# A change to a kernel

A Trainium2 kernel in raw Bass. Each change is traced through the code before it is run; then its result is given, and at the end why.

## The inputs

From the reference program:

~~~python
kernel_name = 'mk_gnn_resnorm_d2_gnn_r8_fe63a2'
~~~

The reference program's inputs, by name, type and shape:

~~~text
x: float32 [12500, 160]
src: int32 [200000]
dst: int32 [200000]
edge_attr_16: float32 [200000, 16]
edge_attr_4: float32 [200000, 4]
edge_attr_8: float32 [200000, 8]
node_vec1: float32 [12500, 1]
L0_gnn_Wsc0: float32 [64, 64]
L0_gnn_Wsc1: float32 [32, 32]
L0_gnn_Wl1_0: float32 [64, 64]
L0_gnn_Wl1_1: float32 [32, 32]
L0_gnn_Wfc1: float32 [8, 64]
L0_gnn_Wfc2: float32 [64, 64]
L0_gnn_Wfc3: float32 [64, 192]
L0_gnn_Wl2_s: float32 [96, 64]
L0_gnn_Wl2_v: float32 [96, 32]
L0_gnn_Wa: float32 [96, 1]
L1_gnn_W_sc0: float32 [64, 64]
L1_gnn_W_sc1: float32 [32, 32]
L1_gnn_W_l1_0: float32 [64, 64]
L1_gnn_W_l1_1: float32 [32, 32]
L1_gnn_fc_W1: float32 [16, 64]
L1_gnn_fc_W2: float32 [64, 192]
L1_gnn_W_l2_0: float32 [96, 64]
L1_gnn_W_l2_1: float32 [96, 32]
~~~

## The kernel

This version passes the check below. Parts that the changes do not touch are left out, as marked.

~~~python
from contextlib import ExitStack
import concourse.bass as bass
from concourse import mybir
F32 = mybir.dt.float32
I32 = mybir.dt.int32
ALU = mybir.AluOpType
ACT = mybir.ActivationFunctionType
AXX = mybir.AxisListType.X
P = 128
N_NODES, N_EDGES = 12500, 200000
MS, MV = 64, 32
DV, D = 3 * MV, 3 * MV + MS
DX = D - P
TILES = 8
PAIRS = TILES // 2
SLOTS = P // TILES
GROUP = TILES * P
GROUPS = -(-N_EDGES // GROUP)
UNROLL = 4
HID = GROUP // 2
WN = 2 * MS + 2 * MV
PN = 2 * P
NT = -(-N_NODES // P)
CH = 7
CHUNKS = NT // CH
QUAD = 4
# ... lines 27 to 32 stand in the diff
NI = 3 * TILES + 1
NB = 5
EA_ROWS = 32
EPS = 1e-5
PREP = 6
DOTS = 3
SPAN_STEPS = 15
PAIR = 2
BLOCKS = NT // PAIR
READY = UNROLL + 2
LATE = 2
COS, SIN = 0.9238795325112867, 0.3826834323650898
assert GROUPS % UNROLL == 0 and NT % CH == 0 and CHUNKS % 2 == 0
assert NT % PAIR == 0 and GROUPS // UNROLL == BLOCKS
# ... lines 47 to 54 left out
W_END = W_ZB + ZW
C_SLOT, C_PMOD, C_TRASH, C_PART, C_LOWER = 0, P, P + 1, P + 2, P + 3
C_IDENT = C_LOWER + P
C_MASK = C_IDENT + P
C_END = C_MASK + 3
class Layer:
    def __init__(self, n, ea, attrs):
        self.n, self.ea, self.attrs = n, ea, attrs
        self.deep = n == 0
# ... lines 64 to 66 left out
        self.own_scale = 1.0 if n == 0 else SIN
class G:
    def __init__(self, j, c):
        self.j, self.c, self.b = j, c, c % UNROLL
    def plus(self, c):
        return G(self.j, self.c + c)
    def times(self, k, plus):
        return self.c * k + plus if self.j is None else self.j * (UNROLL * k) + (self.c * k + plus)
    def slot_count(self, per):
        q = self.c // UNROLL * per + per
        return q if self.j is None else self.j * per + q
    def has(self, lo):
# ... lines 79 to 84 stand in the diff
    with eng.Fori(peeled, GROUPS // UNROLL - 1) as j:
        for c in range(UNROLL):
            body(G(j, c))
    for c in range(GROUPS - UNROLL, GROUPS):
        body(G(None, c))
class Block:
    def __init__(self, i, slot=0, banks=(6, 6, 6)):
        self.i, self.slot, self.banks = i, slot, banks
        self.loads = 1 if slot else i + 1
    def at(self):
        return bass.ds(self.i, 1)
    def tile(self, j):
# ... lines 97 to 101 left out
    def reused(self):
        return self.slot == 0 and (not isinstance(self.i, int) or self.i > 0)
TAIL = (Block(BLOCKS - 2, 1, (5, 4, 7)), Block(BLOCKS - 1, 2, (3, 0, 1)))
def block_at(g, lag, c):
    if g.c % UNROLL != c:
        return None
    if g.j is not None:
        return Block(g.j - lag)
    i = g.c // UNROLL - lag
    return Block(i) if 0 <= i < BLOCKS - 2 else None
def all_blocks(eng, body):
    body(Block(0))
    with eng.Fori(1, BLOCKS) as i:
# ... lines 115 to 132 left out
    after = next_chunk(i, b)
# ... lines 134 to 136 left out
def turns(deep):
    order = ["l1", "h1"] + (["l2", "h2"] if deep else []) + ["gy", "gd1", "gd2"]
    for q in range(PAIRS):
# ... lines 140 to 144 left out
def build(nc, dram):
    layers = [Layer(0, dram["ea8"], 8), Layer(1, dram["ea16"], 16)]
    f_dram = [nc.dram_tensor(f"f{l}", (P * NT, D), F32).ap() for l in range(2)]
    acc_dram = [nc.dram_tensor(f"acc{l}", (ROWS, ZW), F32).ap() for l in range(2)]
    x_in = dram["x"].rearrange("(p k) n -> p k n", k=NT)
    f0_v = f_dram[0].rearrange("(p k) n -> p k n", k=NT)
    base0_dram = nc.dram_tensor("base0", (P * NT, D), F32).ap()
# ... lines 152 to 154 left out
    def block_rows(blocks, blk):
        return blocks[blk.at()].rearrange("a p j n -> (a p) j n")
    acc_b = [blocks_of(a[0:P * NT, :]) for a in acc_dram]
    base0_b, f1_b, out_b = blocks_of(base0_dram), blocks_of(f_dram[1]), blocks_of(dram["out"])
    with ExitStack() as ctx:
# ... lines 160 to 163 left out
        bank = [ctx.enter_context(nc.psum_tensor(f"bank{i}", [P, 512], F32)) for i in range(8)]
        aggA_ps = [bank[0], bank[2]]
        aggB_ps, hid_ps, z_ps = bank[1], bank[5], bank[7]
# ... lines 167 to 170 left out
        base = sb("base", [P, NT, D])
# ... lines 172 to 175 left out
        ysb = sb("ysb", [P, UNROLL, TILES, 4])
        ea = sb("ea", [P, UNROLL, HID])
        bases = sb("bases", [P, GROUPS + 1], I32)
        h1 = sb("h1", [P, HID])
        h2 = sb("h2", [P, 2, HID])
        gath = sb("gath", [P, UNROLL, TILES, D])
        gy = sb("gy", [P, TILES, DV])
        dots = sb("dots", [P, 2, TILES, MV])
        prod = sb("prod", [P, 2, 2, PN])
        sel = sb("sel", [P, 2, TILES, NB, SLOTS])
        rel = sb("rel", [P, TILES])
        slot_col = sb("slot_col", [P, 1])
        place = sb("place", [P, UNROLL, P])
        carry = sb("carry", [P, UNROLL, P])
        zA1, zA2, zB = (sb(n, [P, P]) for n in ("zA1", "zA2", "zB"))
        zrow = sb("zrow", [P, ZW])
        zsum = sb("zsum", [P, UNROLL, ZW])
# ... lines 193 to 200 left out
        zeros = sb("zeros", [P, 3 * ZW])
        xT1 = sb("xT1", [P, 2, CH, P])
        xT2 = sb("xT2", [P, 2, QUADS, P])
        rows_in = sb("rows_in", [P, 2, CH, ZW])
# ... lines 205 to 216 left out
        own_in = xT1[:, :].rearrange("p a t n -> p (a t n)")[:, 0:3 * PAIR * D].rearrange("p (s j n) -> p s j n", s=3, j=PAIR)
        tail_t2 = xT1[:, :].rearrange("p a t n -> p (a t n)")[:, 3 * PAIR * D:3 * PAIR * D + 2 * PAIR * P].rearrange(
            "p (s j n) -> p s j n", s=2, j=PAIR)
        def mine(a, blk):
            return a[:, 0, PAIR * blk.slot:PAIR * blk.slot + PAIR]
        def turned1(blk):
            return xT2[:, blk.slot - 1] if blk.slot else tT1[:, :]
        def turned2(blk):
            return tail_t2[:, blk.slot - 1] if blk.slot else tT2[:, :]
# ... lines 226 to 228 left out
        span = gath[:, 0:2].rearrange("p a t n -> p (a t n)")[:, 0:GROUPS * TILES]
        dst_all = gath[:, 2:4].rearrange("p a t n -> p (a t n)")[:, 0:GROUPS * TILES].bitcast(I32)
        first_all = resid[:, :].rearrange("p a t n -> p (a t n)")[:, 0:GROUPS * TILES].bitcast(I32)
# ... lines 232 to 234 left out
        n0 = {n: sem(f"n0_{n}") for n in (
            "in0", "in1", "turned_in0", "turned_in1", "psum", "made", "quads", "base", "out0", "out1")}
        nb = [{n: sem(f"b{l}_{n}") for n in (
            "in0", "in1", "in2", "step", "variance", "rooted", "inverted", "shifted", "normed", "out")} for l in range(2)]
        for n in ("attr_in", "squared", "base_out", "gains", "transposed", "turned", "psum", "made", "base"):
            nb[0][n] = sem(f"b0_{n}")
        es = []
        for l in range(2):
            e = {n: sem(f"e{l}_{n}") for n in (
                "l1", "h1", "l2", "h2", "w", "prods", "scattered", "evac_b", "evac", "prep", "dots",
                "projected", "z", "combined", "zsum", "stored", "tick", "done",
                "turn", "g_gathered", "added", "acc_zeroed")}
            for n in ("loaded", "ea_in", "gathered"):
# ... lines 248 to 253 left out
            v = eng.value_load(flag[0:1, 0:1], min_val=0, max_val=1)
            with eng.If(v):
                fast(eng, L)
            with eng.Else():
                general(eng, L)
        def load_group(sp, L, at, b, loaded, ea_in):
            sp.dma_start(ints[:, b, :], dram["ints"][at].rearrange("a p n -> (a p) n")).then_inc(loaded, 16)
            sp.dma_start(ysb[:, b], dram["y"][at].rearrange("a p t c -> (a p) t c")).then_inc(loaded, 16)
            sp.dma_start(ea[0:2 * L.attrs, b, :], L.ea[at].rearrange("a r n -> (a r) n")).then_inc(ea_in, 16)
        def load_attr_b(sp):
            sp.dma_start(attr_b[:, :].rearrange("p (i j) -> p i j", j=PAIR),
                         dram["attr"].rearrange("p k -> (p k)").rearrange("(i p j) -> p i j", p=P, j=PAIR)).then_inc(
                             nb[0]["attr_in"], 16)
# ... lines 267 to 282 stand in the diff
            def store(g):
                row = sp.value_load(bases[0:1, g.at()], min_val=0, max_val=N_NODES)
                sp.wait_ge(e["zsum"], g.times(1, 1))
                sp.sem_inc(e["tick"], 1)
                if g.has(-1):
                    sp.wait_ge(e["stored"], g.times(16, 0))
                    sp.sem_inc(e["tick"], 1)
                sp.dma_start(acc_dram[L.n][bass.ds(row, P), :], zsum[:, g.b, :]).then_inc(e["stored"], 16)
            def body(g):
                b = g.b
                if g.has(-UNROLL):
                    sp.wait_ge(e["prods"], g.times(PAIRS, -PAIRS * (UNROLL - 1)))
                    sp.sem_inc(e["tick"], 1)
                load_group(sp, L, g.at(), b, e["loaded"][b], e["ea_in"][b])
                if L.deep and g.j is None and g.c == UNROLL:
                    load_attr_b(sp)
                    sp.wait_ge(n0["base"], CHUNKS)
                if L.deep and g.j is None and UNROLL <= g.c < UNROLL + CHUNKS // 2:
                    store_base(sp, 2 * (g.c - UNROLL))
                    store_base(sp, 2 * (g.c - UNROLL) + 1)
                if g.j is not None or g.c >= STORE_LAG:
                    store(g.plus(-STORE_LAG))
                blk = block_at(g, LATE, 3)
                if blk:
                    load_block(sp, L.n, blk)
            for c in range((LATE + 1) * UNROLL):
                body(G(None, c))
# ... lines 310 to 320 stand in the diff
            if L.deep:
                load_attr_b(sp)
                sp.wait_ge(n0["base"], CHUNKS)
                for k in range(CHUNKS):
                    store_base(sp, k)
            for r in range(0, ROWS, 3 * P):
                sp.dma_start(acc_dram[L.n][r:r + 3 * P, :].rearrange("(p k) n -> p (k n)", k=3),
                             zeros[:, :]).then_inc(e["acc_zeroed"], 16)
            sp.sem_inc(e["turn"], 1)
            with sp.Fori(0, GROUPS) as i:
                sp.wait_ge(e["turn"], i * n + 1)
                sp.sem_inc(e["tick"], 1)
                load_group(sp, L, bass.ds(i, 1), 0, e["loaded"][0], e["loaded"][0])
            sp.wait_ge(e["turn"], GROUPS * n + 1)
            all_blocks(sp, lambda blk: load_block(sp, L.n, blk))
        @block.sync
        def _(sp):
            sp.dma_start(wt[0][:, 0:W_H1], dram["w0"][:, 0:W_H1]).then_inc(s["weights_in0"], 16)
            def load0(i, b):
                if reused(i):
                    sp.wait_ge(n0["psum"], i * CH + (b - 1) * CH)
# ... lines 342 to 345 left out
                if reused(i):
                    sp.wait_ge(n0["base"], i + (b - 1))
# ... lines 348 to 359 left out
            for l in range(2):
                choose(sp, edge_sp, edge_sp_general, layers[l])
            sp.wait_ge(nb[1]["out"], 16 * BLOCKS)
        def gather_tile(g_out, idx, l, done):
            nc.gpsimd.indirect_dma_start(g_out, None, f_dram[l][:, :],
                                         bass.IndirectOffsetOnAxis(ap=idx, axis=0)).then_inc(done, 16)
        def edge_pool(pool, L):
            e = es[L.n]
            def body(g):
                b = g.b
                pool.wait_ge(e["loaded"][b], g.slot_count(32))
                pool.sem_inc(e["tick"], 1)
# ... lines 372 to 378 stand in the diff
            e = es[L.n]
            at, n = turns(L.deep)
            pool.wait_ge(e["acc_zeroed"], 16 * (ROWS // P // 3))
            with pool.Fori(0, GROUPS) as i:
                pool.wait_ge(e["loaded"][0], i * (32 + L.ea_counts) + (32 + L.ea_counts))
                pool.sem_inc(e["tick"], 1)
                for t in range(TILES):
                    gather_tile(gath[:, 0, t, :], ints[:, 0, t:t + 1], L.n, e["g_gathered"])
                for t in range(TILES):
                    pool.wait_ge(e["turn"], i * n + (1 + at[f"add{t}"]))
                    pool.sem_inc(e["tick"], 1)
                    nc.gpsimd.indirect_dma_start(
                        acc_dram[L.n][:, :], bass.IndirectOffsetOnAxis(ap=target[:, :], axis=0),
                        zsum[:, 0, :], None, compute_op=ALU.add).then_inc(e["added"], 16)
                    pool.wait_ge(e["added"], i * (16 * TILES) + 16 * (t + 1))
                    pool.sem_inc(e["turn"], 1)
        @block.gpsimd
        def _(pool):
            def base_rows(i, b):
                pool.wait_ge(n0[f"in{b}"], i * 8 + 16)
                pool.wait_ge(n0["made"], i * CH + (b + 1) * CH)
                pool.wait_ge(n0["quads"], i * QUADS + (b + 1) * QUADS)
                nc.gpsimd.tensor_tensor(base[:, chunk_cols(i, b), :], two[:, b, 1], xn[:, b], ALU.add).then_inc(n0["base"], 1)
# ... lines 402 to 406 left out
            pool.wait_ge(nb[0]["out"], 16 * BLOCKS)
            choose(pool, edge_pool, edge_pool_general, layers[1])
        def narrow(ps, c):
            return ps.rearrange("p (t c j) -> p t c j", c=4, j=SLOTS)[:, :, c, :]
        def broad(ps, c):
            return ps[:, c * P:(c + 1) * P]
        def evacuate_b(cols):
            for rows, c in ((slice(0, DV), 2), (slice(DV, P), 3)):
                last = nc.scalar.activation(by_tile(cols, zB[rows, :]), cols(aggB_ps[rows, :], c), ACT.Copy)
            return last
        def evacuate_a(cols, bank_a):
            lo, hi = slice(0, 64), slice(64, 128)
            for out, rows, c in ((zA1[lo, :], lo, 3), (zA1[hi, :], hi, 2), (zA2[lo, :], hi, 0), (zA2[hi, :], hi, 1)):
                last = nc.scalar.activation(by_tile(cols, out), cols(bank_a[rows, :], c), ACT.Copy)
            return last
        def by_tile(cols, out):
            return out.rearrange("p (t j) -> p t j", j=SLOTS) if cols is narrow else out
        def activate(L, out, ps, fan_in):
            return nc.scalar.activation(out, ps[:, :], L.func, scale=fan_in ** -0.5)
        def block_root(act, l, blk):
            n = nb[l]
            act.wait_ge(n["variance"], blk.i + 1)
            nc.scalar.activation(mine(std, blk), mine(std, blk), ACT.Sqrt).then_inc(n["rooted"], 1)
        def block_normalize(act, l, blk):
            n, out, rows = nb[l], mine(xn, blk), mine(resid, blk)
            if blk.reused():
                if l == 0:
                    act.wait_ge(n["base"], blk.i * PAIR)
# ... lines 435 to 437 left out
            for j in range(PAIR):
                col = PAIR * blk.slot + j
                last = nc.scalar.activation(out[:, j, :], rows[:, j, :], ACT.Identity,
                                            bias=shift[:, 0, col:col + 1], scale=rstd[:, 0, col:col + 1])
            last.then_inc(n["normed"], 1)
            if l == 1:
                act.wait_ge(n["normed"], blk.i + 1)
                act.sem_inc(s["tick"], 1)
                act.dma_start(block_rows(out_b, blk), out).then_inc(n["out"], 16)
        def block_turned(act, blk):
            n, ps = nb[0], bank[blk.banks[0]]
            act.wait_ge(n["transposed"], blk.i + 1)
            nc.scalar.activation(turned2(blk)[0:DX, :, :], ps[0:DX, 2 * P:4 * P].rearrange("p (j n) -> p j n", j=PAIR), ACT.Copy)
            nc.scalar.activation(turned1(blk), ps[:, 0:2 * P].rearrange("p (j n) -> p j n", j=PAIR),
                                 ACT.Copy).then_inc(n["turned"], 1)
        def block_scaled(act, blk, j):
# ... lines 454 to 460 stand in the diff
                act.sem_inc(s["tick"], 1)
                act.dma_start(block_rows(f1_b, blk), out).then_inc(n["out"], 16)
        def edge_act(act, L):
            e = es[L.n]
            def hidden1(g):
                act.wait_ge(e["l1"], g.times(1, 1))
                if L.deep:
                    if g.has(-1):
                        act.wait_ge(e["l2"], g.times(1, 0))
                    activate(L, h1[:, :], hid_ps, L.attrs).then_inc(e["h1"], 1)
                else:
                    if g.has(-2):
                        act.wait_ge(e["w"], g.times(PAIRS, -PAIRS))
                    activate(L, h2[:, g.b % 2, :], hid_ps, L.attrs).then_inc(e["h2"], 1)
            def hidden2(g):
                act.wait_ge(e["l2"], g.times(1, 1))
                if g.has(-2):
# ... lines 478 to 484 stand in the diff
                evacuate_a(narrow, aggA_ps[g.b % 2]).then_inc(e["evac"], 1)
            def zrows(g):
                act.wait_ge(e["projected"], g.times(1, 1))
                if g.has(-1):
                    act.wait_ge(e["combined"], g.times(1, 0))
                nc.scalar.activation(zrow[:, :], z_ps[:, 0:ZW], ACT.Copy).then_inc(e["z"], 1)
            def zsums(g):
                act.wait_ge(e["combined"], g.times(1, 1))
                if g.has(-UNROLL):
                    act.wait_ge(e["stored"], g.times(16, -16 * (UNROLL - 1)))
                nc.scalar.activation(zsum[:, g.b, :], z_ps[:, 0:ZW], ACT.Copy).then_inc(e["zsum"], 1)
            def body(g):
                if g.has(-1):
                    evac(g.plus(-1))
                if g.has(1):
                    hidden1(g.plus(1))
                if g.has(-1):
                    zrows(g.plus(-1))
                if g.has(1) and L.deep:
                    hidden2(g.plus(1))
                if g.has(-1):
                    zsums(g.plus(-1))
                if L.deep:
# ... lines 508 to 521 left out
            if L.deep:
                hidden2(G(None, 0))
            groups(act, body, LATE + 2)
            last, before = G(None, GROUPS - 1), Block(BLOCKS - 3)
            evac(last)
            if L.deep:
                block_turned(act, before)
            zrows(last)
            if L.deep:
                block_scaled(act, before, 0)
            zsums(last)
            if L.deep:
# ... lines 534 to 545 stand in the diff
            e = es[L.n]
            at, n = turns(L.deep)
            with act.Fori(0, GROUPS) as i:
                def turn(name):
                    act.wait_ge(e["turn"], i * n + (1 + at[name]))
                turn("h1")
                activate(L, h1[:, :] if L.deep else h2[:, 0, :], hid_ps, L.attrs).then_inc(e["turn"], 1)
                if L.deep:
                    turn("h2")
                    activate(L, h2[:, 0, :], hid_ps, MS).then_inc(e["turn"], 1)
                for t in range(TILES):
                    turn(f"evac{t}")
                    evacuate_b(broad)
                    evacuate_a(broad, aggA_ps[0]).then_inc(e["turn"], 1)
                    turn(f"z{t}")
                    nc.scalar.activation(zrow[:, :], z_ps[:, 0:ZW], ACT.Copy).then_inc(e["turn"], 1)
                    turn(f"zsum{t}")
                    nc.scalar.activation(zsum[:, 0, :], z_ps[:, 0:ZW], ACT.Copy).then_inc(e["turn"], 1)
            def one(blk):
                block_root(act, L.n, blk)
                block_normalize(act, L.n, blk)
                if L.deep:
# ... lines 568 to 571 left out
        def scaled_rows(act):
            def body(i, b):
                if reused(i):
                    act.wait_ge(n0[f"out{b}"], i * 8)
                    act.wait_ge(n0["base"], i + (b - 1))
                    act.sem_inc(s["tick"], 1)
                for j in range(CH):
                    tile = b * CH + j
                    act.wait_ge(n0["psum"], i * CH + (tile + 1))
                    nc.scalar.activation(two[:, b, :, j, DX:D], row_ps[tile % 2][:, 0:2 * P].rearrange("p (a n) -> p a n", a=2),
                                         ACT.Copy, scale=attr[:, bass.ds((i + b) * CH + j, 1)]).then_inc(n0["made"], 1)
                act.wait_ge(n0["made"], i * CH + (b + 1) * CH)
# ... lines 584 to 601 left out
        def mm(out, lhsT, rhs, start=True, stop=True):
            return nc.tensor.matmul(out, lhsT, rhs, start=start, stop=stop)
        def project(L):
            w = wt[L.n]
            mm(z_ps[:, 0:ZW], zB[:, :], w[:, W_ZB:W_END], True, False)
            mm(z_ps[:, 2 * MV:ZW], zA1[:, :], w[:, W_ZA1:W_ZA2], False, False)
            return mm(z_ps[:, 0:2 * MV], zA2[:, :], w[:, W_ZA2:W_ZB], False, True)
        def weights_mm(L, out, h, q):
            return mm(out[:, 0:2 * WN], h[:, q * P:(q + 1) * P], wt[L.n][:, W_W3:W_ZA1])
        def first_hidden(L, b):
            return mm(hid_ps[:, :], wt[L.n][0:EA_ROWS, W_H1:W_H2], ea[0:EA_ROWS, b, :])
        def block_turn(pe, blk):
            n, ps, rows = nb[0], bank[blk.banks[0]], mine(xn, blk)
            pe.wait_ge(n["normed"], blk.i + 1)
            if blk.reused():
                pe.wait_ge(n["made"], blk.i * PAIR)
                pe.wait_ge(n["base"], blk.i * PAIR)
            for j in range(PAIR):
                nc.tensor.transpose(ps[0:DX, (2 + j) * P:(3 + j) * P], rows[:, j, 0:DX], c_(C_IDENT, P))
                last = nc.tensor.transpose(ps[:, j * P:(j + 1) * P], rows[:, j, DX:D], c_(C_IDENT, P))
            last.then_inc(n["transposed"], 1)
        def block_mm(pe, blk, j):
            n, ps, w = nb[0], bank[blk.banks[1 + j]][:, 0:2 * D].rearrange("p (a n) -> p a n", a=2), wt[1]
            if j == 0:
                pe.wait_ge(n["turned"], blk.i + 1)
            elif blk.banks[1] == blk.banks[2]:
                pe.wait_ge(n["made"], blk.i * PAIR + 1)
                pe.wait_ge(n["base"], blk.i * PAIR + 1)
            mm(ps[:, :, 0:DX], turned2(blk)[0:DX, j, :], w[0:DX, W_N2:W_N2 + 2 * DX].rearrange("p (a n) -> p a n", a=2))
            mm(ps[:, :, DX:D], turned1(blk)[:, j, :],
               w[:, W_N1:W_N2].rearrange("p (a n) -> p a n", a=2)).then_inc(n["psum"], 1)
        def edge_pe(pe, L):
            e = es[L.n]
            def hidden1(g):
                pe.wait_ge(e["ea_in"][g.b], g.slot_count(L.ea_counts))
                if g.has(-1):
                    pe.wait_ge(e["h2"], g.times(1, 0))
                first_hidden(L, g.b).then_inc(e["l1"], 1)
            def hidden2(g):
                pe.wait_ge(e["h1"], g.times(1, 1))
                mm(hid_ps[:, :], wt[L.n][:, W_H2:W_W3], h1[:, :]).then_inc(e["l2"], 1)
            def edge_weights(g, q):
                if q == 0:
                    pe.wait_ge(e["h2"], g.times(1, 1))
                if g.j is not None or g.c * PAIRS + q >= 2:
                    pe.wait_ge(e["prods"], g.times(PAIRS, q - 1))
                weights_mm(L, w_ps[q % 2], h2[:, g.b % 2, :], q).then_inc(e["w"], 1)
            def scatter(g, q):
                if q == 0:
                    pe.wait_ge(e["prep"], g.times(PREP, PREP))
                    if g.has(-1):
                        pe.wait_ge(e["evac_b"], g.times(1, 0))
                    if g.has(-2):
                        pe.wait_ge(e["evac"], g.times(1, -1))
                pe.wait_ge(e["prods"], g.times(PAIRS, q + 1))
                for h in range(2):
                    t = 2 * q + h
                    o = slice(t * 4 * SLOTS, (t + 1) * 4 * SLOTS)
                    blocks = sel[:, g.b % 2, t, :, :].rearrange("p c j -> p (c j)")
                    mm(aggA_ps[g.b % 2][:, o], prod[:, q % 2, h, 0:P], blocks[:, 0:4 * SLOTS])
                    last = mm(aggB_ps[:, o], prod[:, q % 2, h, P:PN], blocks[:, SLOTS:NB * SLOTS])
                last.then_inc(e["scattered"], 1)
            def projection(g):
                pe.wait_ge(e["evac"], g.times(1, 1))
                if g.has(-1):
                    pe.wait_ge(e["zsum"], g.times(1, 0))
# ... lines 668 to 680 stand in the diff
                    scatter(g, q)
                    if q == 0 and g.has(-1):
                        projection(g.plus(-1))
                    if q == 1 and g.has(1) and L.deep:
                        hidden2(g.plus(1))
                    if q == 2 and g.has(-1):
                        combine(g.plus(-1))
                    if q == PAIRS - 1 and g.has(2):
                        hidden1(g.plus(2))
                    if L.deep and q == 0:
                        before = block_at(g, LATE + 1, 0)
                        if before:
                            block_turn(pe, before)
                    if L.deep and q == 1:
                        for j in range(PAIR):
                            before = block_at(g, LATE + 1, 1 + j)
                            if before:
                                block_mm(pe, before, j)
            hidden1(G(None, 0))
            if L.deep:
                hidden2(G(None, 0))
            hidden1(G(None, 1))
            edge_weights(G(None, 0), 0)
            groups(pe, body, LATE + 2 if L.deep else 1)
            last, before = G(None, GROUPS - 1), Block(BLOCKS - 3)
            if L.deep:
                block_turn(pe, before)
            projection(last)
            if L.deep:
                block_mm(pe, before, 0)
            combine(last)
            if L.deep:
# ... lines 713 to 719 stand in the diff
            e = es[L.n]
            at, n = turns(L.deep)
            with pe.Fori(0, GROUPS) as i:
                def turn(name):
                    pe.wait_ge(e["turn"], i * n + (1 + at[name]))
                pe.wait_ge(e["loaded"][0], i * (32 + L.ea_counts) + (32 + L.ea_counts))
                pe.sem_inc(e["tick"], 1)
                turn("l1")
                first_hidden(L, 0).then_inc(e["turn"], 1)
                if L.deep:
                    turn("l2")
                    mm(hid_ps[:, :], wt[L.n][:, W_H2:W_W3], h1[:, :]).then_inc(e["turn"], 1)
                for q in range(PAIRS):
                    turn(f"w{q}")
                    weights_mm(L, w_ps[0], h2[:, 0, :], q).then_inc(e["turn"], 1)
                    for h in range(2):
                        t = 2 * q + h
                        turn(f"drow{t}")
                        nc.tensor.transpose(z_ps[:, 0:P], spread[:, :], c_(C_IDENT, P)).then_inc(e["turn"], 1)
                        turn(f"scatter{t}")
                        blocks = wide[:, :, :].rearrange("p c j -> p (c j)")
                        mm(aggA_ps[0][:, :], prod[:, 0, h, 0:P], blocks[:, 0:4 * P])
                        mm(aggB_ps[:, :], prod[:, 0, h, P:PN], blocks[:, P:NB * P]).then_inc(e["turn"], 1)
# ... lines 743 to 745 left out
                        mm(z_ps[:, 0:ZW], place[:, 0, :], zrow[:, :]).then_inc(e["turn"], 1)
# ... lines 747 to 750 left out
            if L.deep:
                all_blocks(pe, one)
        @block.tensor
        def _(pe):
            pe.wait_ge(s["weights_scaled"], 1)
            def chunk0(i, b):
                pe.wait_ge(n0[f"turned_in{b}"], i * 16 + 32)
                for j in range(CH):
                    tile = b * CH + j
                    if j % QUAD == 0:
# ... lines 761 to 764 left out
                        mm(quad_ps[q][:, 0:cols], xT2[:, b, q, :], wt[0][:, W_N2:W_N2 + cols])
                    if reused(i) or tile >= 2:
                        pe.wait_ge(n0["made"], i * CH + (tile - 1))
                    mm(row_ps[tile % 2][:, 0:2 * P], xT1[:, b, j, :], wt[0][:, W_N1:W_N2]).then_inc(n0["psum"], 1)
# ... lines 769 to 771 left out
            mm(z_ps[0:1, 0:1], worst[:, 14:15], ones[:, 0:1]).then_inc(s["span_sum"], 1)
# ... lines 773 to 775 left out
            pe.wait_ge(nb[0]["made"], PAIR * BLOCKS)
            pe.wait_ge(nb[0]["base"], PAIR * BLOCKS)
            choose(pe, edge_pe, edge_pe_general, layers[1])
        def vector_times_y(rows, y):
            return nc.vector.tensor_tensor(
                gy[:, :, :].rearrange("p t (c u) -> p t c u", c=3), rows[:, :, 0:DV].rearrange("p t (c u) -> p t c u", c=3),
                y[:, :, 0:3].unsqueeze(3).to_broadcast([P, TILES, 3, MV]), ALU.mult)
# ... lines 783 to 786 left out
        def pair_products(out, w, rows, dot):
            w3 = w[:, 0:2 * WN].rearrange("p (h n) -> p h n", h=2)
            nc.vector.tensor_tensor(out[:, :, 0:P].rearrange("p h (k u) -> p h k u", k=2),
                                    w3[:, :, 0:P].rearrange("p h (k u) -> p h k u", k=2),
                                    rows[:, :, DV:D].unsqueeze(2).to_broadcast([P, 2, 2, MS]), ALU.mult)
            nc.vector.tensor_tensor(out[:, :, P:P + DV].rearrange("p h (c u) -> p h c u", c=3),
                                    w3[:, :, P:P + MV].unsqueeze(2).to_broadcast([P, 2, 3, MV]),
                                    rows[:, :, 0:DV].rearrange("p h (c u) -> p h c u", c=3), ALU.mult)
            return nc.vector.tensor_tensor(out[:, :, P + DV:PN], w3[:, :, P + MV:WN], dot, ALU.mult)
        SUM_STEPS = 6
        def block_step(dve, l, blk, k):
            dve.wait_ge(nb[l]["step"], blk.i * SUM_STEPS + k)
        def block_sums(dve, l, blk):
            n, rows, out = nb[l], mine(rows_in, blk), mine(resid, blk)
            cols = slice(PAIR * blk.slot, PAIR * blk.slot + PAIR)
# ... lines 802 to 805 left out
            dve.wait_ge(n[f"in{blk.slot}"], blk.loads * (32 if l == 0 else 16))
            if blk.reused():
                dve.wait_ge(n["normed"], blk.i)
            if l == 0:
                nc.vector.tensor_tensor(gain[:, cols].unsqueeze(2), attr_sq[:, blk.tiles()].unsqueeze(2),
                                        rows[:, :, D:ZW], ALU.mult).then_inc(n["step"], 1)
# ... lines 812 to 814 left out
            for j in range(PAIR):
                own = (own_in[:, blk.slot, j, :] if l == 0 else
                       base[:, blk.tile(j), :].rearrange("p a n -> p (a n)"))
                nc.vector.scalar_tensor_tensor(out=out[:, j, :], in0=rows[:, j, 0:D],
                                               scalar=gain[:, PAIR * blk.slot + j:PAIR * blk.slot + j + 1],
                                               in1=own, op0=ALU.mult, op1=ALU.add).then_inc(n["step"], 1)
        def block_moments(dve, l, blk):
            n, rows = nb[l], mine(resid, blk)
            for j in range(PAIR):
                block_step(dve, l, blk, 2 + j)
                nc.vector.bn_stats(stats[:, PAIR * blk.slot + j, :], rows[:, j, :]).then_inc(n["step"], 1)
            block_step(dve, l, blk, 5)
            dve.sem_inc(s["tick"], 1)
            for j in range(PAIR):
                last = nc.vector.bn_aggr(mv[:, 0, PAIR * blk.slot + j, :], stats[:, PAIR * blk.slot + j, :])
            last.then_inc(n["step"], 1)
# ... lines 831 to 833 left out
        def block_invert(dve, l, blk):
            n = nb[l]
            dve.wait_ge(n["rooted"], blk.i + 1)
            nc.vector.reciprocal(mine(rstd, blk), mine(std, blk)).then_inc(n["inverted"], 1)
            dve.wait_ge(n["inverted"], blk.i + 1)
            nc.vector.scalar_tensor_tensor(out=mine(shift, blk).unsqueeze(2), in0=mine(mv, blk)[:, :, 0:1], scalar=-1.0,
                                           in1=mine(rstd, blk).unsqueeze(2), op0=ALU.mult,
                                           op1=ALU.mult).then_inc(n["shifted"], 1)
        def block_base(dve, blk, j):
            n, ps = nb[0], bank[blk.banks[1 + j]]
            col = PAIR * blk.slot + j
            if j == 0:
                nc.vector.tensor_copy(own_gain[:, PAIR * blk.slot:PAIR * blk.slot + PAIR],
# ... lines 847 to 852 stand in the diff
        def edge_dve(dve, L):
            e = es[L.n]
            def prods(g, q):
                if q == 0:
                    dve.wait_ge(e["dots"], g.times(DOTS, DOTS))
                dve.wait_ge(e["w"], g.times(PAIRS, q + 1))
                if g.j is not None or g.c * PAIRS + q >= 2:
                    dve.wait_ge(e["scattered"], g.times(PAIRS, q - 1))
                pair_products(prod[:, q % 2], w_ps[q % 2], gath[:, g.b, 2 * q:2 * q + 2, :],
                              dots[:, g.b % 2, 2 * q:2 * q + 2, :]).then_inc(e["prods"], 1)
            def prep(g, part):
                b, d = g.b, g.b % 2
                def step(ins):
                    ins.then_inc(e["prep"], 1)
                def own(k):
                    dve.wait_ge(e["prep"], g.times(PREP, k))
                if part == 0:
                    dve.wait_ge(e["loaded"][b], g.slot_count(32))
                    if g.has(-2):
                        dve.wait_ge(e["scattered"], g.times(PAIRS, -PAIRS))
                    if g.has(-UNROLL):
                        dve.wait_ge(e["combined"], g.times(1, -(UNROLL - 1)))
                    window, window_before = (
                        (bases[:, (g.c + k):(g.c + k) + 1] if g.j is None else bases[:, bass.ds(g.j * UNROLL + (g.c + k), 1)])
                        for k in (0, -1 if g.has(-1) else 0))
                    step(nc.vector.tensor_tensor(rel[:, :], ints[:, b, TILES:2 * TILES],
                                                 ints[:, b, 2 * TILES:3 * TILES], ALU.subtract))
                    step(nc.vector.scalar_tensor_tensor(out=slot_col[:, :], in0=ints[:, b, 3 * TILES:NI],
                                                        scalar=c_(C_PMOD, 1), in1=window, op0=ALU.add, op1=ALU.subtract))
                    step(nc.vector.scalar_tensor_tensor(out=carry[:, b, 0:1], in0=window, scalar=c_(C_PART, 1),
                                                        in1=window_before, op0=ALU.subtract, op1=ALU.is_equal))
                    own(1)
                    step(nc.vector.tensor_tensor(
                        sel[:, d, :, NB - 1, :], rel[:, :].unsqueeze(2).to_broadcast([P, TILES, SLOTS]),
                        c_(C_SLOT, SLOTS).unsqueeze(1).to_broadcast([P, TILES, SLOTS]), ALU.is_equal))
                    own(2)
                    step(nc.vector.tensor_scalar(place[:, b, :], c_(C_SLOT, P), slot_col[:, 0:1], None, ALU.is_equal))
                else:
                    own(4)
                    step(nc.vector.tensor_tensor(
                        sel[:, d, :, 0:NB - 1, :],
                        sel[:, d, :, NB - 1, :].unsqueeze(2).to_broadcast([P, TILES, NB - 1, SLOTS]),
# ... lines 895 to 908 stand in the diff
                            prep(after, q)
                        else:
                            dot(after, q - 2)
                        if q == 3:
                            dot(after, 2)
                    if q == 1:
                        blk = block_at(g, LATE, 1)
                        if blk:
                            block_sums(dve, L.n, blk)
                        blk = block_at(g, LATE, 3)
                        if blk:
                            block_invert(dve, L.n, blk)
                    if q == 2 and L.deep:
# ... lines 922 to 926 left out
                        blk = block_at(g, LATE, 1)
                        if blk:
                            block_moments(dve, L.n, blk)
            first = G(None, 0)
            prep(first, 0)
            prep(first, 1)
            for k in range(DOTS):
                dot(first, k)
            groups(dve, body, LATE + 2)
            if L.deep:
                for j in range(PAIR):
                    block_base(dve, Block(BLOCKS - 3), j)
# ... lines 939 to 948 stand in the diff
            e = es[L.n]
            at, n = turns(L.deep)
            with dve.Fori(0, GROUPS) as i:
                def turn(name):
                    dve.wait_ge(e["turn"], i * n + (1 + at[name]))
                def done(ins):
                    ins.then_inc(e["turn"], 1)
                turn("gy")
                dve.wait_ge(e["g_gathered"], i * (16 * TILES) + 16 * TILES)
                done(vector_times_y(gath[:, 0], ysb[:, 0]))
                turn("gd1")
                done(sum_xy(dots[:, 0]))
                turn("gd2")
                done(sum_z(dots[:, 0]))
                for q in range(PAIRS):
                    turn(f"prod{q}")
                    done(pair_products(prod[:, 0], w_ps[0], gath[:, 0, 2 * q:2 * q + 2, :], dots[:, 0, 2 * q:2 * q + 2, :]))
                    for t in (2 * q, 2 * q + 1):
                        dst = ints[:, 0, TILES + t:TILES + t + 1]
# ... lines 968 to 971 left out
                        done(nc.vector.tensor_copy(dst_row[:, :], z_ps[:, 0:P]))
# ... lines 973 to 977 left out
                        done(nc.vector.tensor_scalar(place[:, 0, :], dst_row[:, :], slot_col[:, 0:1], None, ALU.is_equal))
                        turn(f"prep_c{t}")
                        done(nc.vector.tensor_tensor_reduce(
                            out=earlier[:, :], in0=place[:, 0, :], in1=c_(C_LOWER, P), scale=1.0, scalar=0.0,
# ... lines 982 to 988 left out
            def one(blk):
# ... lines 990 to 992 left out
                if L.deep:
# ... lines 994 to 996 left out
        def scale_node_weights(L):
            w, own_s, own_v = wt[L.n], MS ** -0.5, MV ** -0.5
            for f, c in ((1.0, 0), (L.own_scale, 1)):
# ... lines 1000 to 1003 left out
                last = nc.vector.tensor_scalar(of_vx, of_vx, own_v * f, None, ALU.mult)
            return last
# ... lines 1006 to 1010 left out
        def scaled_quads(dve, c):
            b = c % 2
            if c >= 2:
                dve.wait_ge(n0[f"out{b}"], c // 2 * 16)
                dve.wait_ge(n0["base"], c - 1)
            for q in range(QUADS):
                lo, n = q * QUAD, min(QUAD, CH - q * QUAD)
                dve.wait_ge(n0["psum"], c * CH + lo + 1)
# ... lines 1019 to 1023 left out
        def _(dve):
# ... lines 1025 to 1043 left out
            def per_group(ap):
                return ap.rearrange("p (g t) -> p g t", t=TILES)
            def of_groups(lo):
                return bases[:, lo:lo + GROUPS].unsqueeze(2).to_broadcast([P, GROUPS, TILES])
# ... lines 1048 to 1052 left out
            link(nc.vector.tensor_tensor(span, dst_all, first_all, ALU.subtract))
            scaled_quads(dve, 4)
            extreme(0, span, ALU.max)
            link(extreme(1, span, ALU.min))
            scaled_quads(dve, 5)
            link(nc.vector.tensor_tensor(per_group(span), per_group(dst_all), of_groups(1), ALU.subtract))
            scaled_quads(dve, 6)
            link(extreme(2, span, ALU.max))
            scaled_quads(dve, 7)
            link(nc.vector.tensor_tensor(per_group(span), per_group(dst_all), of_groups(0), ALU.subtract))
            scaled_quads(dve, 8)
            link(extreme(3, span, ALU.min))
# ... lines 1065 to 1071 stand in the diff
                in1=ready, op0=ALU.mult, op1=ALU.subtract))
            link(extreme(12, span[:, 0:last_block], ALU.max))
            nc.vector.tensor_scalar(worst[:, 13:14], worst[:, 12:13], 0.5 - PAIR * P, None, ALU.is_gt)
            for a, lim, op in ((0, SLOTS - 0.5, ALU.is_gt), (1, -0.5, ALU.is_lt), (2, 0.5, ALU.is_gt),
                               (3, -0.5, ALU.is_lt)):
                nc.vector.tensor_scalar(worst[:, 5 + a:6 + a], worst[:, a:a + 1], lim, None, op)
            link(nc.vector.tensor_scalar(worst[:, 9:10], worst[:, 4:5], P - 0.5, None, ALU.is_gt))
            scaled_quads(dve, 10)
            link(nc.vector.tensor_tensor(worst[:, 5:7], worst[:, 5:7], worst[:, 7:9], ALU.add))
            link(nc.vector.tensor_tensor(worst[:, 10:11], worst[:, 5:6], worst[:, 6:7], ALU.add))
            link(nc.vector.tensor_tensor(worst[:, 11:12], worst[:, 10:11], worst[:, 9:10], ALU.add))
            link(nc.vector.tensor_tensor(worst[:, 14:15], worst[:, 11:12], worst[:, 13:14], ALU.add))
# ... lines 1084 to 1091 left out
            nc.vector.tensor_scalar(flag[0:1, :], z_ps[0:1, 0:1], 0.5, None, ALU.is_lt).then_inc(s["flag_set"], 1)
# ... lines 1093 to 1095 left out
def kernel(**inputs):
# ... lines 1097 to 1100 left out
    pad = GROUPS * GROUP - N_EDGES
# ... lines 1102 to 1107 left out
    src = np.pad(arr["src"], (0, pad)).reshape(GROUPS, TILES, P)
    dst = np.pad(arr["dst"], (0, pad), mode="edge").reshape(GROUPS, TILES, P)
    first = np.broadcast_to(dst[:, None, :, 0], (GROUPS, P, TILES))
    slot_first = np.repeat(dst[:, :, 0], SLOTS, 1)[:, :, None]
    ints = np.concatenate([src.transpose(0, 2, 1), dst.transpose(0, 2, 1), first, slot_first], 2)
    ends = np.zeros(1, dst.dtype), np.full(1, N_NODES, dst.dtype)
    bases = np.broadcast_to(np.concatenate([ends[0], dst[1:, 0, 0], ends[1]]), (P, GROUPS + 1))
    y = np.pad(arr["edge_attr_4"][:, [1, 2, 3, 0]], ((0, pad), (0, 0))).reshape(GROUPS, TILES, P, 4).transpose(0, 2, 1, 3)
    def hidden_in(a):
        n = a.shape[1]
        a = np.pad(a, ((0, pad), (0, 0))).reshape(GROUPS, PAIRS, 2, P, n)
        return a.transpose(0, 2, 4, 1, 3).reshape(GROUPS, 2 * n, HID)
# ... lines 1120 to 1122 left out
    consts[:, C_PMOD] = p % SLOTS
# ... lines 1124 to 1128 left out
    def weights(l, l1_s, l1_v, sc_s, sc_v, h, w3, l2_s, l2_v, a):
# ... lines 1130 to 1150 left out
        if a is not None:
# ... lines 1152 to 1166 left out
    dram = {k[3:]: nc.dram_tensor(k, v.shape, mybir.dt.from_np(v.dtype), kind="ExternalInput").ap()
            for k, v in arrays.items()}
    dram["out"] = nc.dram_tensor("out_x", (P * NT, D), F32, kind="ExternalOutput").ap()
# ... lines 1170 to 1172 left out
~~~

## The check

Each version is built for the chip and then run in the instruction-level simulator with its race detector on. The run must end, and the outputs must be finite and agree with the reference within bounds. A version can fail by a data race, a semaphore race, a deadlock, NaN or inf, wrong values, a read of memory that it has not written, or a refusal by the build. The simulator fills memory that was never written with NaN and refuses most reads of bytes that still belong to an earlier tile. The race detector takes semaphore waits and drains, with what follows from them, as order. Queue order serves between TensorE's matmuls and transposes, except in the row-tile case below; on another engine it does not order a compute instruction's write after an earlier compute instruction's read, whatever the distance. It also counts as data races, when nothing orders them, two engines on one PSUM bank and 32-partition quadrant, reads included; two matmuls from different row tiles of one tiling mode into one bank and quadrant; and two Pool instructions in which different Q7 cores both read or both write the same 16 partitions, the cores being counted from each operand's start partition. A wait on an engine's compute instruction covers its earlier compute instructions. Most reads of SBUF or PSUM bytes last written under another tensor's name are refused, padding included.

## Change 1, to the kernel above

~~~diff
--- before.py
+++ after.py
@@ -27,6 +27,8 @@
 QUADS = -(-CH // QUAD)
 W_PARTS = (0, 0, 0, 1, 1, 1, 2, 2)
 HELPED = 4
+LAST_TILES = -(-(N_EDGES - (GROUPS - 1) * GROUP) // P)
+LAST_PAIRS = -(-LAST_TILES // 2)
 ROWS = P * NT + P
 TRASH = P * NT
 ZW = D + 1
@@ -79,6 +81,10 @@
         return self.j is not None or 0 <= self.c + lo < GROUPS
     def at(self):
         return bass.ds(self.c, 1) if self.j is None else bass.ds(self.j * UNROLL + self.c, 1)
+def last_group(g):
+    return g.j is None and g.c == GROUPS - 1
+def pairs_of(g):
+    return LAST_PAIRS if last_group(g) else PAIRS
 def groups(eng, body, peeled):
     for c in range(peeled * UNROLL):
         body(G(None, c))
@@ -267,16 +273,18 @@
         def store_base(sp, k):
             cols = slice(k * CH, (k + 1) * CH)
             sp.dma_start(base0_v[:, cols, :], base[:, cols, :]).then_inc(nb[0]["base_out"], 16)
+        def load_own(sp, blk):
+            sp.dma_start(own_in[:, blk.slot], block_rows(base0_b, blk)).then_inc(nb[0][f"in{blk.slot}"], 16)
         def load_block(sp, l, blk):
             n = nb[l]
             if blk.reused():
                 sp.wait_ge(n["variance"], blk.i)
                 sp.sem_inc(s["tick"], 1)
             sp.dma_start(mine(rows_in, blk), block_rows(acc_b[l], blk)).then_inc(n[f"in{blk.slot}"], 16)
-            if l == 0:
+            if l == 0 and blk.slot == 0:
                 if blk.first():
                     sp.wait_ge(n["base_out"], 16 * CHUNKS)
-                sp.dma_start(own_in[:, blk.slot], block_rows(base0_b, blk)).then_inc(n[f"in{blk.slot}"], 16)
+                load_own(sp, blk)
         STORE_LAG = UNROLL + 1
         def edge_sp(sp, L):
             e = es[L.n]
@@ -310,11 +318,16 @@
             with sp.Fori(LATE + 1, GROUPS // UNROLL) as j:
                 for c in range(UNROLL):
                     body(G(j, c))
+            if L.deep:
+                for blk in TAIL:
+                    load_own(sp, blk)
             for c in range(GROUPS - STORE_LAG, GROUPS):
                 store(G(None, c))
+                if c == GROUPS - UNROLL + READY - UNROLL - 1:
+                    sp.wait_ge(e["stored"], 16 * (c + 1))
+                    load_block(sp, L.n, TAIL[0])
             sp.wait_ge(e["stored"], 16 * GROUPS)
-            for blk in TAIL:
-                load_block(sp, L.n, blk)
+            load_block(sp, L.n, TAIL[1])
         def edge_sp_general(sp, L):
             e = es[L.n]
             _, n = turns(L.deep)
@@ -372,7 +385,7 @@
                 if g.has(-UNROLL):
                     pool.wait_ge(e["prods"], g.times(PAIRS, -PAIRS * (UNROLL - 1)))
                     pool.sem_inc(e["tick"], 1)
-                for t in range(TILES):
+                for t in range(LAST_TILES if last_group(g) else TILES):
                     gather_tile(gath[:, b, t, :], ints[:, b, t:t + 1], L.n, e["gathered"][b])
             groups(pool, body, 1)
         def edge_pool_general(pool, L):
@@ -454,7 +467,10 @@
             n, ps, out = nb[0], bank[blk.banks[1 + j]], two[:, 0, 0, PAIR * blk.slot:PAIR * blk.slot + PAIR]
             if j == 0 and blk.reused():
                 act.wait_ge(n["out"], blk.i * 16)
-            act.wait_ge(n["base"], blk.i * PAIR + (j + 1))
+            if blk.slot == 0:
+                act.wait_ge(n["base"], blk.i * PAIR + (j + 1))
+            else:
+                act.wait_ge(n["psum"], blk.i * PAIR + (j + 1))
             nc.scalar.activation(out[:, j, :], ps[:, 0:D], ACT.Copy, scale=attr_b[:, blk.tile(j)]).then_inc(n["made"], 1)
             if j == PAIR - 1:
                 act.wait_ge(n["made"], blk.i * PAIR + PAIR)
@@ -478,7 +494,7 @@
                     act.wait_ge(e["w"], g.times(PAIRS, -PAIRS))
                 activate(L, h2[:, g.b % 2, :], hid_ps, MS).then_inc(e["h2"], 1)
             def evac(g):
-                act.wait_ge(e["scattered"], g.times(PAIRS, PAIRS))
+                act.wait_ge(e["scattered"], g.times(PAIRS, pairs_of(g)))
                 if g.has(-1):
                     act.wait_ge(e["projected"], g.times(1, 0))
                 evacuate_b(narrow).then_inc(e["evac_b"], 1)
@@ -534,12 +550,9 @@
                 block_scaled(act, before, 1)
             for blk in TAIL:
                 block_root(act, L.n, blk)
-            for blk in TAIL:
                 block_normalize(act, L.n, blk)
-            if L.deep:
-                for blk in TAIL:
+                if L.deep:
                     block_turned(act, blk)
-                for blk in TAIL:
                     for j in range(PAIR):
                         block_scaled(act, blk, j)
         def edge_act_general(act, L):
@@ -668,13 +681,14 @@
                 project(L).then_inc(e["projected"], 1)
             def combine(g):
                 pe.wait_ge(e["z"], g.times(1, 1))
-                last = mm(z_ps[:, 0:ZW], place[:, g.b, :], zrow[:, :], True, not g.has(-1))
+                rows = slice(0, pairs_of(g) * 2 * SLOTS)
+                last = mm(z_ps[:, 0:ZW], place[rows, g.b, :], zrow[rows, :], True, not g.has(-1))
                 if g.has(-1):
                     last = mm(z_ps[:, 0:ZW], carry[:, g.b, :], zsum[:, (g.b - 1) % UNROLL, :], False, True)
                 last.then_inc(e["combined"], 1)
             def body(g):
-                for q in range(PAIRS):
-                    if q < PAIRS - 1:
+                for q in range(pairs_of(g)):
+                    if q < pairs_of(g) - 1:
                         edge_weights(g, q + 1)
                     elif g.has(1):
                         edge_weights(g.plus(1), 0)
@@ -713,7 +727,6 @@
                 block_mm(pe, before, 1)
                 for blk in TAIL:
                     block_turn(pe, blk)
-                for blk in TAIL:
                     for j in range(PAIR):
                         block_mm(pe, blk, j)
         def edge_pe_general(pe, L):
@@ -847,6 +860,8 @@
                                       attr_b[:, blk.tiles()]).then_inc(n["gains"], 1)
                 dve.wait_ge(n["gains"], blk.i + 1)
             dve.wait_ge(n["psum"], blk.i * PAIR + (j + 1))
+            if blk.slot:
+                dve.wait_ge(n["made"], blk.i * PAIR + (j + 1))
             nc.vector.scalar_tensor_tensor(out=base[:, blk.tile(j), :].rearrange("p a n -> p (a n)"), in0=ps[:, D:2 * D],
                                            scalar=own_gain[:, col:col + 1], in1=mine(xn, blk)[:, j, :], op0=ALU.mult,
                                            op1=ALU.add).then_inc(n["base"], 1)
@@ -895,14 +910,15 @@
                         ysb[:, b].unsqueeze(3).to_broadcast([P, TILES, NB - 1, SLOTS]), ALU.mult))
             def dot(g, k):
                 if k == 0:
-                    dve.wait_ge(e["gathered"][g.b], g.slot_count(16 * TILES))
+                    padding = TILES - LAST_TILES if last_group(g) else 0
+                    dve.wait_ge(e["gathered"][g.b], g.slot_count(16 * TILES) - 16 * padding)
                     vector_times_y(gath[:, g.b], ysb[:, g.b]).then_inc(e["dots"], 1)
                 else:
                     dve.wait_ge(e["dots"], g.times(DOTS, k))
                     (sum_xy if k == 1 else sum_z)(dots[:, g.b % 2]).then_inc(e["dots"], 1)
             def body(g):
                 after = g.plus(1)
-                for q in range(PAIRS):
+                for q in range(pairs_of(g)):
                     prods(g, q)
                     if g.has(1):
                         if q < 2:
@@ -939,10 +955,8 @@
             for blk in TAIL:
                 block_sums(dve, L.n, blk)
                 block_moments(dve, L.n, blk)
-            for blk in TAIL:
                 block_invert(dve, L.n, blk)
-            if L.deep:
-                for blk in TAIL:
+                if L.deep:
                     for j in range(PAIR):
                         block_base(dve, blk, j)
         def edge_dve_general(dve, L):
@@ -1065,7 +1079,7 @@
             link(nc.vector.tensor_tensor(span[:, 0:GROUPS], bases[:, 1:GROUPS + 1], bases[:, 0:GROUPS], ALU.subtract))
             link(extreme(4, span[:, 0:GROUPS], ALU.max))
             scaled_quads(dve, 9)
-            last_block = BLOCKS - 2
+            last_block = BLOCKS - 1
             ready = bases[:, UNROLL:UNROLL * (last_block + 1)].rearrange("p (i c) -> p i c", c=UNROLL)[:, :, READY - UNROLL:READY - UNROLL + 1]
             link(nc.vector.scalar_tensor_tensor(
                 out=span[:, 0:last_block].unsqueeze(2), in0=c_(C_SLOT, last_block).unsqueeze(2), scalar=float(PAIR * P),
~~~

### Trace

1. The hunks in order.
- Constants: `LAST_TILES`, `LAST_PAIRS`.
- Helpers: `last_group`, `pairs_of`.
- SP: `load_own` is split out of `load_block`. It touches `own_in` and `in0`/`in1`/`in2`.
- SP tail: own rows load early, and `TAIL[0]` loads inside the final store loop (`stored`, `rows_in`).
- Pool: fewer gathers in the last group (`gath`, `gathered`).
- Act `block_scaled`: tail waits on `psum` instead of `base`.
- Act `evac`: smaller `scattered` target. Act tail: loops merged per block.
- PE `combine`: partition slice of `place` and `zrow`. PE `body`: trip count from `pairs_of(g)`. PE tail: loops merged.
- DVE `block_base`: extra wait on `made`. `dot`: smaller `gathered` target. `body`: trip count from `pairs_of(g)`. DVE tail: loops merged.
- Flag computation: `last_block` becomes `BLOCKS - 1`.

2. Numbers. GROUP = 1024 and GROUPS = 196, since 195 * 1024 = 199680. The remainder is 320 edges, so LAST_TILES = 3 and LAST_PAIRS = 2. SLOTS = 16, NT = 98, BLOCKS = 49. `last_group` holds only for `G(None, 195)`, which is traced by `for c in range(GROUPS - UNROLL, GROUPS)` as c = 192..195.

3. SP tail. The condition `c == GROUPS - UNROLL + READY - UNROLL - 1` is 196 - 4 + 6 - 4 - 1 = 193. After store 193 the queue waits `stored >= 16 * 194`, then loads block 47, rows 12032 to 12287. Could a later store still touch them? The flag test now spans i = 0..47, and the slice `bases[:, 4:196]` has 192 entries, 48 rows of 4. Column 2 is `bases[4i + 6]`, so i = 47 tests `bases[194]` against 256 * 48 = 12288. Window 194 starts at or above 12288 whenever the fast path is chosen, which closes the overlap.

4. Own rows. `load_own` for slots 1 and 2 adds 16 each to `in1` and `in2`. Then `load_block` with a nonzero slot adds one more 16 and skips `load_own`. `block_sums` waits `blk.loads * 32` = 32 for layer 0, which both DMAs supply. The `base_out` wait came earlier on the same SP queue for block 0. The counts agree.

5. Pool and `dot`. In slot 3, group 195 has `slot_count(128)` = 49 * 128 = 6272, less 16 * 5 = 6192. Pool issues 48 groups of 128 plus 3 * 16, which is 6144 + 48 = 6192. Tiles 3 to 7 of `gath[:, 3]` keep group 191's rows, written and finite, so `vector_times_y` reads initialised data.

6. `evac(195)` waits `scattered >= 195 * 4 + 2` = 782. PE supplies four per group for 195 groups and two for the last, also 782. The accumulator columns of unscattered tiles hold group 193's results in bank 2 and group 194's in bank 1. These are old but finite, and `combine` contracts only rows 0 to 63 of `zrow`. Those are the 64 slots of four tiles, the scattered ones. The operands both start at partition 0, so the slice is legal.

7. PE `body`, middle trip g = 100. Here q runs 0..3: `projection(99)` at q = 0, `hidden2(101)` at q = 1 when deep, `combine(99)` at q = 2, `hidden1(102)` at q = 3. Each combine adds one to `combined`, so it reaches 100 during this body.

8. PE `body`, last trip g = 195, `range(pairs_of(g))` = 0, 1. At q = 0, `edge_weights(195, 1)` and `scatter(195, 0)` are issued, then `projection(194)`. At q = 1 the branch `elif g.has(1)` is false and `scatter(195, 1)` follows. What happens to `if q == 2 and g.has(-1): combine(g.plus(-1))`? It is still keyed to q == 2, which this trip never reaches. Is `combine(194)` issued elsewhere? The lines after `groups(pe, body, ...)` hold `projection(last)` and `combine(last)`, both for 195. The tail hunk adds no combine. So `combined` has 194 increments, from groups 0..193, when `projection(last)` is reached.

9. Who needs that increment? Act `body(195)` runs `evac(194)`, then `zrows(194)`, which waits `projected >= 195`. Projections 0..194 meet it, and its `combined >= 194` is also met. Next `zsums(194)` executes `act.wait_ge(e["combined"], g.times(1, 1))`, that is 195. The value is 194, so Act stops there, before `evac(last)`.

10. Can PE get past? `projection(last)` begins `pe.wait_ge(e["evac"], g.times(1, 1))` = 196. That increment comes only from `evac(195)`, queued on Act behind the blocked `zsums(194)`. Its second wait, `zsum >= 195`, also depends on `zsums(194)`. The only remaining increment of `combined`, in `combine(last)`, sits behind `projection(last)` on PE. The cycle is closed: Act waits for PE's `combined`, PE waits for Act's `evac`.

11. Is the fast path really entered? The test for block i wants `bases[4i + 6] >= 256(i + 1)`. A group spans about 12500 / 195.3 = 64 nodes, so `bases[4i + 6]` is near 256i + 384. That leaves roughly 128 nodes of margin if destinations are spread evenly. The input distribution is not printed in full. The other limits in the flag are unchanged. The general path does not use `combine` or `pairs_of`, so it would escape the fault, but the fast path is what this version is built to speed up.

12. DVE last trip: `prods(195, 0)` and `prods(195, 1)`, with prep and dots skipped because `has(1)` is false. `block_at(g, LATE, 1)` and `block_at(g, LATE, 3)` at q == 1 are still reached, with c = 195 % 4 = 3. The lines under `q == 2` are left out, so they cannot be judged; `block_at(g, LATE, 1)` at q == 1 gives None at c = 3.

13. Tail orders. For block 47, DVE runs sums, moments, invert (waits `rooted`), then base (waits `psum`, `made`). Act runs root, normalize, turned, scaled (waits `psum`). PE runs turn (waits `normed`), then mm (waits `turned`). No ring appears among these. The swap is consistent too: Act reads the bank after `psum`, and DVE reads it after Act's `made`, so the two engines stay apart on the bank.

14. Weighing: the new counts for gathers, scatters, loads and tail blocks agree. The shortened PE loop drops `combine(194)`, and the resulting cycle between PE and Act holds on every schedule of the fast path, in the first layer already. The forecast is that the run stops with Act waiting for `combined` at 195 and PE waiting for `evac` at 196, before any wrong value reaches an output.

Verdict before the run: it deadlocks (chance of passing: 4 in 100).

### Result

The version deadlocked.

~~~text
DeadlockException: Deadlock detected!
simulate(): machine quiescent with 12 timeline(s) still parked — deadlock:
  Core 0: PE waits for ACT, ACT waits for PE.
  The program has branches, so an instruction said to be still to come may never run.
  Core 0: PE is stuck at I-5509 (EventSemaphore, just before kernel.py:633): b0_normed (Sem131) is 46 and must be >= 47. ACT I-3201 (Activation, kernel.py:453) would add 1, but comes 4 instructions after I-3196, where ACT is stuck; 4 more instructions would add to it.
  Core 0: ACT is stuck at I-3196 (EventSemaphore, just before kernel.py:511): e0_combined (Sem165) is 194 and must be >= 195. PE I-5524 (Matmult, kernel.py:616) would add 1, but comes 12 instructions after I-5509, where PE is stuck.
  Core 0: DVE is stuck at I-7913 (TensorScalarPtr, kernel.py:865): b0_psum (Sem149) is 92 and must be >= 93. PE I-5521 (Matmult, kernel.py:616) wo
~~~

## Trying a fix

Step 8 found it: `combine(194)` is never issued, so Act stands at `e0_combined` 194 of 195. PE stops earlier than step 10 said, in `block_turn`, at `b0_normed` 46 of 47. The last trip must issue that combine at its final `q`, after `projection(194)`.

~~~diff
--- before.py
+++ after.py
@@ -698,5 +698,5 @@
                     if q == 1 and g.has(1) and L.deep:
                         hidden2(g.plus(1))
-                    if q == 2 and g.has(-1):
+                    if q == min(2, pairs_of(g) - 1) and g.has(-1):
                         combine(g.plus(-1))
                     if q == PAIRS - 1 and g.has(2):
~~~

`combine(194)` now follows `scatter(195, 1)`, so `combined` reaches 195 and Act can go on to normalize block 46. Its wait for `z` at 195 needs only `projection(194)`, issued one trip of `q` earlier. All other trips keep `q == 2`. The risk left is what the deadlock hid: the left-out DVE lines under `q == 2`, the 64-row matmul in `combine(195)`, and the reordered tail, whose printed counts agree. A pass is likelier than not. Chance of passing: 82 in 100.

The patched version passed the check.

The run confirms that the deadlock is gone; hunks were not tested singly, and the patched version was not run on a chip. The patch cures the fault and takes back no part of the change. Two words are too strong. "must issue that combine at its final `q`": `q == 0`, after `projection(194)`, would serve too. "needs only `projection(194)`": `zrows(194)` also follows `evac(194)` and waits for `combined` at 194; both can be met.

## Why change 1 failed

The rule that decides this comes from the code: one `combine` must be issued for each group, because Act's `zsums(g)` waits for `combined` to reach g + 1. Before the change every group ran `PAIRS` = 4 trips of `q`, so the body of group 195 reached `q == 2` and issued the `combine` of its neighbour.

A chip would be harmed too: the debugging page of the Trainium skill lists unsatisfiable semaphore waits as a cause of hangs, and here the missing increment exists on no schedule.

The trace in hindsight. Step 8 decided it, and step 9 gives the Act wait exactly as reported. The PE end of the cycle is false.

Step 8, "when `projection(last)` is reached": it is never reached. Steps 10 and 14, which have PE waiting for `evac` at 196: layer 0 is deep, so PE parks earlier, in `block_turn(pe, before)`. The `evac` wait would close a cycle as well, but stands behind that one.

Step 11 left open whether the input meets the flag; the stop on `e0_combined` settles that the fast path ran. Step 12 rested in part on left-out lines. The patched version keeps the counts and tail orders of steps 3 to 6 and 13 and passes.

To carry over. When a loop's trip count is shortened for one group, list every `if q == k` in its body and check that work belonging to a neighbouring group, such as `combine(g.plus(-1))`, is still issued, in that trip or elsewhere, ahead of every wait that depends on it.
